# A change to a kernel

A Trainium2 kernel in raw Bass. Each change is traced through the code before it is run; then its result is given, and at the end why.

## The inputs

From the reference program:

~~~python
kernel_name = 'mk_gnn_preln_d1_gnn_r32_729cb2'
~~~

The reference program's inputs, by name, type and shape:

~~~text
x: float32 [3125, 160]
src: int32 [50000]
dst: int32 [50000]
edge_attr_4: float32 [50000, 4]
node_vec1: float32 [3125, 1]
L0_gnn_wm000: float32 [64, 1, 64]
L0_gnn_wm011: float32 [64, 1, 32]
L0_gnn_wm101: float32 [32, 1, 32]
L0_gnn_wm110: float32 [32, 1, 64]
L0_gnn_lm0: float32 [64, 64]
L0_gnn_lm1: float32 [32, 32]
L0_gnn_wu000: float32 [64, 64, 64]
L0_gnn_wu011: float32 [64, 32, 32]
L0_gnn_wu101: float32 [32, 64, 32]
L0_gnn_wu110: float32 [32, 32, 64]
L0_gnn_lu0: float32 [64, 64]
L0_gnn_lu1: float32 [32, 32]
~~~

## The kernel

This version passes the check below. Parts that the changes do not touch are left out, as marked.

~~~python
from contextlib import ExitStack
import numpy as np
import concourse.bass as bass
from concourse import mybir
def gnn_layer(nc, x, src, dst, edge_attr, wm000, wm011, wm101, wm110, lm0, lm1,
              wu000, wu011, wu101, wu110, lu0, lu1, out):
    f32, i32 = mybir.dt.float32, mybir.dt.int32
    ALU, ACT, AX = mybir.AluOpType, mybir.ActivationFunctionType, mybir.AxisListType
    N, D = x.shape
    E = src.shape[0]
    M0, M1 = lm0.shape[0], lm1.shape[0]
    V = 3 * M1
    P = 128
    NB = 25
    B = N // NB
    assert B * NB == N and B <= P and M0 + V == D
    NS = -(-NB // 2)
    REC = 6
    PP, T, W, SPLIT = 121, 16, 8, 2
    HT = T // 2
    LEN = PP * T
    assert (LEN + NS * (W - 1)) // W <= SPLIT * P
    NL = -(-E // LEN)
    EC = NL * T
    NHL = 2 * NL
# ... lines 26 to 30 left out
    NLP = NL + NL % 2
# ... lines 32 to 35 left out
    GT = 2
    GWIN = GT * P // W
    WINDOWS = min(NL * ((LEN + NS * (W - 1)) // W), (E + NL * NS * (W - 1)) // W)
    NG = (WINDOWS + NS * (GWIN - 1)) // GWIN
    NT = NG * GT
    DUMP = NG * GWIN
    NROW = DUMP + NL * SPLIT * P
    NJ = -(-NG // P)
    NSLOT = 8
    NPART = 2
    AHEAD = 2
    ZB, ZS, ZH, TW = D, 2 * D, 2 * D + M1, 2 * D + M1 + V
    ZW = TW + V
    GW = D + M1
# ... lines 50 to 57 left out
    TQ = 4
    HC = 16
    VA = M0 - 2 * HC
    VF = 16
    NTC = C0 - HC
    UL = P // M1
# ... lines 64 to 69 stand in the diff
    h_dram = nc.dram_tensor("h_dram", (N, D), f32, kind="Internal").ap()
    h0t_dram = nc.dram_tensor("h0t_dram", (NB, M0, B), f32, kind="Internal").ap()
    h1t_dram = nc.dram_tensor("h1t_dram", (NB, M1, 3, B), f32, kind="Internal").ap()
    rec_dram = nc.dram_tensor("rec_dram", (NROW, WREC), f32, kind="Internal").ap()
    gblk_dram = nc.dram_tensor("gblk_dram", (NJ, P), i32, kind="Internal").ap()
    SPLITS = ((0, 112), (112, B))
    ctx = ExitStack()
    with ctx:
        def sb(name, shape, dt=f32):
            return ctx.enter_context(nc.sbuf_tensor(name, shape, dt))
        def sem(name):
            return ctx.enter_context(nc.semaphore(name))
        hx_sb = sb("hx_sb", [B, NB, D])
        ident = sb("ident", [P, P])
        gblk_i = sb("gblk_i", [P, NJ * P], i32)
        s = {n: sem(n) for n in (
            "nodes_loaded", "src_loaded", "dst_loaded", "attrs_loaded", "zero_sent", "pads_set",
# ... lines 87 to 95 stand in the diff
        h_sb = eb("h_sb", [B, NB, D])
        src_i = eb("src_i", [PP, EC], i32)
        dst_i = eb("dst_i", [PP, EC], i32)
# ... lines 99 to 128 left out
        X2 = eb("X2", [PP, NL, 2, NS])
# ... lines 130 to 133 left out
        gsm_i = eb("gsm_i", [P, NJ], i32)
# ... lines 135 to 140 left out
        scattered = [sem(f"scattered{i}") for i in range(RING)]
# ... lines 142 to 150 left out
        qcol = eb("qcol", [P, SPLIT])
        dump = eb("dump", [P, NLP])
        gnum = eb("gnum", [P, NJ])
# ... lines 154 to 161 stand in the diff
        U1 = eb("U1", [V, 3 * V])
        cps = early.enter_context(nc.psum_tensor("count_prefix", [P, 2, 512], f32))
        psH = early.enter_context(nc.psum_tensor("psH", [P, 512], f32))
        psTab = early.enter_context(nc.psum_tensor("psTab", [P, 2, 512], f32))
        tab_stored = [sem(f"tab_stored{i}") for i in range(TABS)]
        n_small = []
        pconst = early.enter_context(nc.psum_tensor("psum_consts", [P, 512], f32))
        iw_ps = pconst[:, 0:P]
        ic_ps = pconst[:, P:P + NCOMBO]
# ... lines 171 to 182 stand in the diff
            @block.sync
            def _(sp):
                sp.wait_ge(s["pads_set"], 1)
                for r0, r1 in ((0, 112), (112, FULL)):
                    sp.dma_start(src_i[r0:r1, :], src[r0 * EC:r1 * EC].rearrange("(p t) -> p t", t=EC)
# ... lines 188 to 191 left out
                for r0, r1 in ((0, 112), (112, FULL)):
                    sp.dma_start(dst_i[r0:r1, :], dst[r0 * EC:r1 * EC].rearrange("(p t) -> p t", t=EC)
                                 ).then_inc(s["dst_loaded"], 16)
                    sp.dma_start(ea[r0:r1, :, :].rearrange("p t c -> p (t c)"),
                                 edge_attr[r0 * EC:r1 * EC, :].rearrange("(p t) c -> p (t c)", t=EC)
# ... lines 197 to 203 left out
                for r0, r1 in SPLITS:
                    sp.dma_start(hx_sb[r0:r1, :, :], xv[r0:r1, :, :]).then_inc(s["nodes_loaded"], 16)
# ... lines 206 to 214 left out
                for k in range(3):
                    rows = slice(k * M1, (k + 1) * M1)
                    for c, of in enumerate((lm1, wm101[:, 0, :], lu1)):
                        load_small(U1[rows, c * V + k * M1:c * V + (k + 1) * M1], of)
                n_small.append(len(small))
                sp.wait_ge(s["consts_made"], 17)
                sp.wait_ge(s["rows_spread"], 1)
                pieces = DUMP * WREC // (P * ZCOL)
# ... lines 223 to 239 stand in the diff
                        sp.dma_start(h1t_dram[b, :, k, :], h1T[k * M1:(k + 1) * M1, slot, :]).then_inc(h0T_stored[slot], 16)
# ... lines 241 to 256 stand in the diff
                pool.memset(src_i[r0:PP, TAIL:EC], NS * 2 * B).then_inc(s["pads_set"], 1)
                pool.memset(dst_i[r0:PP, TAIL:EC], 0).then_inc(s["pads_set"], 1)
                pool.memset(ea[r0:PP, TAIL:EC, :], 0.0).then_inc(s["pads_set"], 1)
# ... lines 260 to 285 left out
                row(zeros[:, :].rearrange("p (r f) -> p r f", f=REC)[:, :, 1], [[1, ZCOL // REC]], 0, ZSTEP
                    ).then_inc(s["rows_spread"], 1)
# ... lines 288 to 291 left out
                pool.tensor_tensor(U1[:, 2 * V:], U1[:, 2 * V:], ident[0:V, 0:V], ALU.add).then_inc(s["U_ready"], 1)
                def add_x(b):
                    pool.wait_ge(s["tab_copied"], b + 1)
                    pool.tensor_tensor(hx_sb[:, b, 0:M0].rearrange("p (i f) -> p i f", i=2),
                                       hx_sb[:, b, 0:M0].rearrange("p (i f) -> p i f", i=2),
                                       tab[:, b % TABS, 2 * D:512].rearrange("p (i f) -> p i f", f=M1)[:, 1:6:4, :],
                                       ALU.add).then_inc(s["x_added"], 1)
                    pool.tensor_tensor(hx_sb[:, b, M0:D].rearrange("p (u k) -> p u k", k=3),
                                       hx_sb[:, b, M0:D].rearrange("p (u k) -> p u k", k=3),
                                       tab[:, b % TABS, 2 * D + M0:3 * D].rearrange("p (k u) -> p u k", k=3),
                                       ALU.add).then_inc(s["x_added"], 1)
                for i in range(NL + LAG):
                    if i % 2 == 1 and i < NL:
# ... lines 305 to 308 left out
                        cs = slice(i * T, (i + 1) * T)
                        recs = recs_of(i).rearrange("p (t c f) -> p t c f", c=NCOMBO, f=REC)
                        pool.tensor_tensor(
                            recs, marks[:, i // 2 % 2, :, :].unsqueeze(3).broadcast_to([PP, T, NCOMBO, REC]),
                            rec[:, cs, None, :].broadcast_to([PP, T, NCOMBO, REC]), ALU.mult
# ... lines 314 to 329 left out
                for r in range(RING):
                    pool.wait_ge(scattered[r], 16 * SPLIT * ((NL - r + RING - 1) // RING))
            @block.scalar
            def _(act):
# ... lines 334 to 341 left out
                for part, c in ((U0[:, 0:M0], 1 / np.sqrt(M0)), (U0[:, M0:2 * M0 + M1], 1 / np.sqrt(FAN_M)),
                                (U0[:, 2 * M0 + M1:], 1 / np.sqrt(M0)), (U1[:, 0:V], 1 / np.sqrt(M1)),
                                (U1[:, V:2 * V], 1 / np.sqrt(FAN_M)), (U1[:, 2 * V:], 1 / np.sqrt(M1))):
                    act.activation(part, part, ACT.Copy, scale=float(c)).then_inc(s["U_scaled"], 1)
                act.wait_ge(s["nodes_loaded"], 32)
                for b in range(NB):
                    act.activation(h_sb[:, b, :], hx_sb[:, b, :], ACT.Copy, accum_out=sums_x[:, 0, b:b + 1]
                                   ).then_inc(s["means_ready"], 1)
                act.wait_ge(s["means_ready"], NB)
                act.activation(nrm[:, 0, :], sums_x[:, 0, :], ACT.Copy, scale=-1.0 / D).then_inc(s["means_ready"], 1)
                act.wait_ge(s["means_ready"], NB + 1)
                for b in range(NB):
                    act.activation(h_sb[:, b, :], hx_sb[:, b, :], ACT.Square, bias=nrm[:, 0, b:b + 1],
                                   accum_out=sums_x[:, 1, b:b + 1]).then_inc(s["squares_ready"], 1)
                act.wait_ge(s["squares_ready"], NB)
                act.wait_ge(s["consts_made"], 18)
# ... lines 358 to 368 stand in the diff
                    slot = b % 2
                    act.wait_ge(s["tab_ready"], b + 1)
# ... lines 371 to 373 left out
                    act.activation(tab[:, b % TABS, :], psTab[0:B, slot, :], ACT.Copy).then_inc(s["tab_copied"], 1)
# ... lines 375 to 386 left out
                def relu(b):
                    act.activation(h_sb[:, b, 0:M0], hx_sb[:, b, 0:M0], ACT.Relu, bias=nrm[:, 3, b:b + 1],
                                   scale=nrm[:, 2, b:b + 1]).then_inc(s["h_ready"], 1)
# ... lines 390 to 401 stand in the diff
                            copy_table(b - 1)
                        copy_turned(b)
                stage_list(NL - 1)
                copy_table(NB - 1)
            @block.tensor
            def _(pe):
                pe.wait_ge(s["consts_made"], 17)
                pe.wait_ge(s["counts_ready"], 1)
                for i in range(2):
                    part = cnt[:, i * HALF_L:(i + 1) * HALF_L, :].rearrange("p l b -> p (l b)")
                    cols = slice(i * 256, i * 256 + HALF_L * NS)
                    pe.matmul(cps[:, 1, cols], ones[0:PP, :], part, start=True, stop=True)
                    last = pe.matmul(cps[0:PP, 0, cols], lower[0:PP, 0:PP], part, start=True, stop=True)
                last.then_inc(s["prefix_ready"], 1)
                def sum_list(i):
# ... lines 417 to 423 left out
                    for t in range(T):
                        last = pe.matmul(psS[0:n, i % 2, 0:P], recs[:, t * n:(t + 1) * n], wins[:, t * P:(t + 1) * P],
                                         start=t == 0, stop=t == T - 1)
                    last.then_inc(s["lists_summed"], 1)
                def turn_block(b):
                    pe.wait_ge(s["h_ready"], 2 * b + 2)
                    if b > 0:
                        pe.wait_ge(s["hT_copied"], 2 * b)
                    pe.transpose(psH[0:V, 128:128 + B], h_sb[:, b, M0:D], ident[0:B, 0:B])
                    pe.transpose(psH[0:M0, 0:B], h_sb[:, b, 0:M0], ident[0:B, 0:B]).then_inc(s["h_turned"], 1)
                def multiply_block(b):
                    slot = b % 2
                    pe.wait_ge(s["hT_copied"], 2 * b + 2)
# ... lines 437 to 443 stand in the diff
                    pe.matmul(to[:, 3 * D:512], h0, U0[:, 3 * M0:], start=True, stop=True)
                    pe.matmul(thirds[:, :, M0:D], h1, U1[:, :].rearrange("p (i f) -> p i f", i=3),
                              start=True, stop=True).then_inc(s["tab_ready"], 1)
# ... lines 447 to 452 left out
                pe.wait_ge(s["ranked"], 1)
                for i in range(NL):
# ... lines 455 to 461 left out
                turn_list(NL - 1)
                multiply_block(NB - 1)
            @block.vector
            def _(dve):
# ... lines 466 to 480 left out
                link(dve.tensor_tensor(OH[:, :, :, :], iota_b[0:PP, None, None, :].broadcast_to([PP, HT, NHL, NS]),
                                       bv.rearrange("p h t -> p t h").unsqueeze(3).broadcast_to([PP, HT, NHL, NS]),
# ... lines 483 to 488 left out
                dve.tensor_tensor(cnt[:, 0:NL, :], c2[:, :, 0, :], c2[:, :, 1, :], ALU.add).then_inc(s["counts_ready"], 1)
# ... lines 490 to 506 left out
                dve.sem_inc(s["ranked"], 1)
# ... lines 508 to 510 left out
                def rank_lists(l0, l1):
                    h0, h1 = 2 * l0, 2 * l1
# ... lines 513 to 526 left out
                def place_windows():
# ... lines 528 to 554 left out
                    dve.sem_inc(s["places_ready"], 1)
# ... lines 556 to 559 left out
                    dve.tensor_scalar(gsm_i[:, :], gsm[:, :, NS], float(NS - 1), None, ALU.min
                                      ).then_inc(s["gblk_ready"], 1)
                def build_list(i):
# ... lines 563 to 568 left out
                    last = dve.tensor_tensor(wins, iw_ps[0:PP, None, :].broadcast_to([PP, T, P]),
                                             winh[:, cs].unsqueeze(2).broadcast_to([PP, T, P]), ALU.is_equal)
                    if i % 2 == 1:
                        last.then_inc(s["lists_built"], 1)
                        return
                    n[0] += 1
                    last.then_inc(s["v"], 1)
# ... lines 576 to 590 left out
                def norms():
                    dve.wait_ge(s["std_ready"], 1)
                    link(dve.reciprocal(nrm[:, 2, :], nrm[:, 1, :]))
                    dve.tensor_tensor(nrm[:, 3, :], nrm[:, 0, :], nrm[:, 2, :], ALU.mult).then_inc(s["norm_ready"], 1)
# ... lines 595 to 605 left out
        def lb(name, shape, dt=f32):
            return ctx.enter_context(nc.sbuf_tensor(name, shape, dt))
# ... lines 608 to 615 left out
        hs_in = [sem("hs_in0"), sem("hs_in1")]
        h0T_in = [sem("h0T_in0"), sem("h0T_in1")]
        hb_in = sem("hb_in")
        h1b_in = [sem("h1b_in0"), sem("h1b_in1")]
# ... lines 620 to 623 left out
        Z = sums.enter_context(nc.sbuf_tensor("Z", [P, NSLOT, GT, ZW], f32))
# ... lines 625 to 628 left out
        gp = sums.enter_context(nc.psum_tensor("G_part", [P, NPART, 512], f32))
        q = {n: sem(n) for n in (
            "numbers_made", "G_zeroed", "G_added", "one_hots", "products", "distances", "G_part_ready",
            "rv_step", "indices_made", "weights_loaded", "weights_scaled")}
        gathered = [sem(f"gathered{i}") for i in range(NSLOT)]
        assert NSLOT % NPART == 0
        LOADS = (0, 4, 16, 40, 80, 130, 180, NG)
        recs_loaded = [sem(f"recs_loaded{i}") for i in range(len(LOADS) - 1)]
# ... lines 637 to 639 left out
        def load_of(g):
            return [c for c in range(len(LOADS) - 1) if LOADS[c] <= g < LOADS[c + 1]][0]
        with sums, nc.Block() as block:
            @block.sync
            def _(sp):
                for c in range(len(LOADS) - 1):
                    g0, g1 = LOADS[c], LOADS[c + 1]
                    sp.dma_start(rec_all[:, g0 * GT:g1 * GT, :].rearrange("p (g j) f -> p g (j f)", j=GT),
                                 slots_of[:, g0:g1, :]).then_inc(recs_loaded[c], 16)
                wl = q["weights_loaded"]
                sp.dma_start(W110[:, :], wm110[:, 0, :]).then_inc(wl, 16)
                for i in range(2):
                    sp.dma_start(W0[i * M0:(i + 1) * M0, 0:HC, :],
                                 wu000[i * HC:(i + 1) * HC].rearrange("u v w -> v u w")).then_inc(wl, 16)
                sp.dma_start(W0[:, HC:C0, :],
                             wu000[2 * HC:M0].rearrange("u v w -> (u v) w").rearrange("(c p) w -> p c w", p=P)
# ... lines 656 to 662 left out
                hv = h_dram.rearrange("(b p) f -> p b f", p=B)
                for i in range(2):
                    sp.dma_start(hb[i * M0:(i + 1) * M0, :, :].rearrange("p u n -> p (u n)")[:, None, :],
                                 h0t_dram[0:1, i * HC:(i + 1) * HC, :].rearrange("b u n -> b (u n)")[None, :, :]
                                 .broadcast_to([M0, 1, HC * B])).then_inc(hb_in, 16)
                for f in range(2):
                    for i in range(UL):
                        sp.dma_start(h1b[i * M1:(i + 1) * M1, f * C1 // 2:(f + 1) * C1 // 2, :, :].rearrange("p c k n -> p (c k n)")[:, None, :],
                                     h1t_dram[0:1, i * C1 + f * C1 // 2:i * C1 + (f + 1) * C1 // 2].rearrange(
                                         "b c k n -> b (c k n)")[None, :, :].broadcast_to([M1, 1, C1 // 2 * 3 * B])
                                     ).then_inc(h1b_in[f], 16)
                for b in range(2):
                    for r0, r1 in SPLITS:
                        sp.dma_start(hs[r0:r1, b, :], hv[r0:r1, b, :]).then_inc(hs_in[b], 16)
# ... lines 677 to 679 left out
            def _(pool):
                pool.iota(nodes[:, :], pattern=[[1, 2 * B]], base=1, channel_multiplier=0,
                          allow_small_or_imprecise_dtypes=True).then_inc(q["numbers_made"], 1)
# ... lines 683 to 689 stand in the diff
                        t = g * GT + j
                        pool.indirect_dma_start(
                            Z[:, slot, j, 0:TW], None, table,
                            bass.IndirectOffsetOnAxis(ap=idx[:, t:t + 1], axis=0)).then_inc(gathered[slot], 16)
            @block.scalar
            def _(act):
                def make_indices(c):
                    act.wait_ge(recs_loaded[c], 16)
                    ts = slice(LOADS[c] * GT, LOADS[c + 1] * GT)
                    act.activation(idx[:, ts], rec_all[:, ts, 1], ACT.Copy).then_inc(q["indices_made"], 1)
# ... lines 700 to 703 left out
                act.wait_ge(q["numbers_made"], 2)
                for g in range(NG):
                    slot, turn = g % NSLOT, g // NSLOT
# ... lines 707 to 713 stand in the diff
                        act.activation(O[:, slot, j, :], nodes[:, :], ACT.Abs, bias=rec_all[:, g * GT + j, 0:1],
                                       scale=-1.0).then_inc(q["distances"], 1)
# ... lines 716 to 730 left out
            def _(pe):
                for g in range(NG):
# ... lines 733 to 737 left out
                    for i in range(2):
                        to = gp[0:B, slot % NPART, i * GW:(i + 1) * GW]
                        for j in range(GT):
                            of = O[:, slot, j, i * B:(i + 1) * B]
                            pe.matmul(to, of, Z[:, slot, j, 0:GW], start=j == 0, stop=False)
                            last = pe.matmul(to[:, M0:D], of, Z[:, slot, j, TW:ZW], start=False, stop=j == GT - 1)
                    last.then_inc(q["G_part_ready"], 1)
            @block.vector
            def _(dve):
                dve.memset(G[:, :, :], 0.0).then_inc(q["G_zeroed"], 1)
                dve.wait_ge(q["G_zeroed"], 1)
                def products(g):
# ... lines 750 to 756 stand in the diff
                    dve.tensor_tensor(zs[:, :, TW:ZW].rearrange("p j (k u) -> p j k u", k=3),
                                      zs[:, :, None, ZS:ZH].broadcast_to([P, GT, 3, M1]), vecs, ALU.mult
                                      ).then_inc(q["products"], 1)
                    for j in range(GT):
                        dve.scalar_tensor_tensor(Z[:, slot, j, 0:D], Z[:, slot, j, ZB:ZS], rec_all[:, g * GT + j, 5:6],
                                                 Z[:, slot, j, 0:D], ALU.mult, ALU.add).then_inc(q["products"], 1)
                    dve.wait_ge(q["rv_step"], g + 1)
                    dve.wait_ge(q["products"], (GT + 2) * g + GT + 1)
                    dve.tensor_reduce(zs[:, :, D:GW], rv[:, h, :, :, :].rearrange("p j k u -> p j u k"), AX.X, ALU.add
                                      ).then_inc(q["products"], 1)
                def add(g, at):
# ... lines 768 to 771 left out
                    dve.tensor_tensor(G[0:B, bass.ds(at, 1), :], G[0:B, bass.ds(at, 1), :],
                                      gp[0:B, part:part + 1, 0:2 * GW], ALU.add).then_inc(q["G_added"], 1)
                for g in range(AHEAD):
                    products(g)
                for g0 in range(0, NG, NSLOT):
                    m = min(NSLOT, NG - g0)
                    at = nc.values_load_multi_w_load_instructions(
                        gblk_i[0:1, g0:g0 + m], engines=[mybir.EngineType.DVE], min_val=0, max_val=NS - 1,
                        skip_runtime_bounds_check_because="VectorE made it as a count, clamped to NS - 1")[1]
# ... lines 781 to 785 left out
        def ub(name, shape):
            return up.enter_context(nc.sbuf_tensor(name, shape, f32))
        Gs = ub("Gs", [B, 2, GW])
        G_nodes = G[:, :, :].rearrange("p s (i f) -> p (s i) f", i=2)
        vT = ub("vT", [M1, 2, B])
        a1s = ub("a1_repeated", [B, 2, 3, P])
        a_sb = ub("agg", [B, 2, D])
        a00 = ub("a00", [B, 2, 2, M0])
        a0T = ub("a0T", [P, 2, B])
        pairsT = ub("pairsT", [P, 2, HC, B])
# ... lines 796 to 798 left out
        PT = ub("PT", [P, 2, TQ, B])
        sumT = ub("sumT", [P, 2, B])
        fold = ub("fold", [P, M0])
        prod = ub("prod", [B, 2, 3, M1, 2, M1])
        vsum = ub("vsum", [B, 2, 3, M1])
        res = ub("res", [B, 2, D])
        psA = up.enter_context(nc.psum_tensor("psA", [P, 2, 512], f32))
        psO = up.enter_context(nc.psum_tensor("psO", [P, 2, 512], f32))
        psT = up.enter_context(nc.psum_tensor("psT", [P, 2, 512], f32))
        psP = up.enter_context(nc.psum_tensor("psP", [P, 2, 512], f32))
        u = {n: sem(n) for n in (
            "block_staged", "preparing", "prepared", "T_ready", "T_used", "kinds_added", "vsum_ready", "scalars_ready", "vectors_ready", "pairs_by_vector", "pairs_by_pool", "rows_paired",
            "chunks_transposed", "chunks_copied", "chunks_summed", "res_stored",
            "loads_begun", "fold_made", "sums_copied", "out0_ready",
# ... lines 813 to 816 left out
        stored = [sem("stored0"), sem("stored1")]
# ... lines 818 to 840 left out
        def has(b):
            return not isinstance(b, int) or b < NB
        def pairs_free(b):
            return 1 if isinstance(b, int) and b == 0 else b * NQ - NQ + 2
        def vectors(a, slot):
            return a[:, slot, M0:D].rearrange("p (k u) -> p k u", k=3)
        with up, nc.Block() as block:
            @block.scalar
            def _(act):
                act.sem_inc(u["chunks_copied"], 2)
                act.sem_inc(u["prepared"], 1)
                act.sem_inc(u["rows_paired"], VF)
                def stage(b, slot):
                    act.activation(Gs[:, slot, :], G_nodes[0:B, bass.ds(b, 1), :].rearrange("p b f -> p (b f)"),
                                   ACT.Copy).then_inc(u["block_staged"], 1)
                    act.activation(a1s[:, slot, :, :].rearrange("p k (i v) -> p k i v", v=M1),
                                   G_nodes[0:B, bass.ds(b, 1), M0:D].rearrange("p b (k v) -> p (b k) v", v=M1)
                                   .unsqueeze(2).broadcast_to([B, 3, UL, M1]), ACT.Copy).then_inc(u["block_staged"], 1)
                def prepare(b, slot, part):
                    act.wait_ge(u["preparing"], 3 * b + 1 + part)
# ... lines 861 to 867 stand in the diff
                    elif part == 1:
                        copy(a_sb[:, slot, :], psA[0:B, 0, 0:D])
                        copy(a00[:, slot, :, :], psA[0:B, 0, None, 0:M0].broadcast_to([B, 2, M0]))
                    else:
                        copy(a0T[:, slot, :], psA[:, 1, 0:B])
                def pair(b, slot, r):
                    row = 2 * HC + r
# ... lines 875 to 881 left out
                def step(b, slot, nxt):
                    for c in range(NQ):
# ... lines 884 to 891 left out
                        if c == GT_AT - 1 and has(b + 2):
                            stage(b + 2, slot)
                        if c == GT_AT and has(b + 2):
# ... lines 895 to 899 left out
                for i in range(2):
                    half = slice(i * M0, (i + 1) * M0)
# ... lines 902 to 910 left out
            def _(pe):
                pe.sem_inc(u["chunks_summed"], 2)
                idn = ident[0:B, 0:B]
                def prepare(b, slot, part):
# ... lines 915 to 921 stand in the diff
                        pe.wait_ge(u["prepared"], NPREP * b + 2)
                        pe.matmul(psA[0:B, 0, 0:D], idn, Gs[:, slot, 0:D], start=True, stop=False)
# ... lines 924 to 929 stand in the diff
                    if not isinstance(b, int) or b > 0 or i > 0:
                        pe.wait_ge(u["T_used"], 4 * b + 2 * i)
                    pe.wait_ge(u["prepared"], NPREP * b + 6)
                    pe.wait_ge(h0T_in[slot], (b - slot) * 8 + 16)
                    outs = HM * M1 // 2
                    for part in range(2):
                        cols = slice(part * outs, (part + 1) * outs)
                        for kind in (1, 0):
                            rows = slice(0, M0) if kind else slice(M0, P)
                            of = a0T if kind else h0T_u
                            last = pe.matmul(psT[0:B, kind, cols], of[rows, slot, :],
                                             W1[rows, i * HM + part * HM // 2:i * HM + (part + 1) * HM // 2, :]
                                             .rearrange("p w u -> p (w u)"), start=True, stop=True)
                    last.then_inc(u["T_ready"], 1)
# ... lines 944 to 947 left out
                def step(b, slot):
                    nxt = b + 1 if has(b + 1) else None
                    pe.wait_ge(u["pairs_by_vector"], b + 1)
                    pe.wait_ge(u["scalars_ready"], b + 1)
                    chunks = iter(range(NSUM))
                    def sum_chunk(pairs_T, ch):
                        turn = next(chunks)
                        half = slice(turn % 2 * M0, (turn % 2 + 1) * M0)
                        return pe.matmul(psO[half, slot, 0:B], W0[:, ch, :], pairs_T,
                                         start=turn < 2, stop=turn >= NSUM - 2)
                    for c in range(NQ + 1):
                        if c < NQ:
                            pe.wait_ge(u["chunks_copied"], b * NQ + c + 1)
                            if isinstance(b, int) and b == 0 and 2 * TQ * c >= VA - VF:
                                pe.wait_ge(u["first_rows_paired"], 1)
                            else:
                                pe.wait_ge(u["rows_paired"], VA * b + 2 * TQ * (c + 1) + VF * (isinstance(b, int) and b == 0))
                            for m in range(TQ):
                                ch = c * TQ + m
                                last = pe.transpose(psP[:, c % 2, m * B:(m + 1) * B],
                                                    pairs[:, slot, ch * P:(ch + 1) * P], idn)
                            last.then_inc(u["chunks_transposed"], 1)
                        if c == AGG_AT and nxt is not None:
                            prepare(nxt, 1 - slot, 1)
# ... lines 972 to 978 stand in the diff
                        if nxt is not None and c == FIRST_AT:
                            products(nxt, 1 - slot, 0)
                        for ch in range(HC * c // (NQ + 1), HC * (c + 1) // (NQ + 1)):
# ... lines 982 to 985 left out
                        if c == 1 and (not isinstance(b, int) or b > 0):
                            fold_sums(b - 1, 1 - slot)
                        if c > 0:
                            pe.wait_ge(u["chunks_copied"], b * NQ + c + 2)
                            for m in range(TQ):
                                last = sum_chunk(PT[:, (c - 1) % 2, m, :], HC + (c - 1) * TQ + m)
                            last.then_inc(u["chunks_summed"], 1)
# ... lines 993 to 999 stand in the diff
                fold_sums(NB - 1, (NB - 1) % 2)
            @block.gpsimd
            def _(pool):
                def make_pairs(b, slot):
                    pool.wait_ge(u["prepared"], NPREP * b + 3)
                    for f in range(2):
                        pool.wait_ge(h1b_in[f], b * 64 + 64)
                        if f == 0:
                            pool.wait_ge(u["chunks_summed"], pairs_free(b))
                        cs = slice(f * C1 // 2, (f + 1) * C1 // 2)
                        pool.tensor_tensor(qT[:, slot, cs, :, :].rearrange("p c k n -> p c (k n)"),
                                           h1b[:, cs, :, :].rearrange("p c k n -> p c (k n)"),
                                           a1r[:, slot, None, :, :].rearrange("p c k n -> p c (k n)").broadcast_to([P, C1 // 2, 3 * B]),
# ... lines 1013 to 1024 stand in the diff
                                       ).then_inc(u["vectors_ready"], 1)
                def step(b, slot):
                    last = isinstance(b, int) and b == NB - 1
                    if not last:
                        make_pairs(b + 1, 1 - slot)
                    if not isinstance(b, int) or b > 1:
# ... lines 1031 to 1033 left out
                make_pairs(0, 0)
# ... lines 1035 to 1039 left out
            def _(dve):
                dve.sem_inc(u["scalars_ready"], 2)
                def make_pairs(b, slot):
                    dve.wait_ge(u["prepared"], NPREP * b + 6)
                    dve.wait_ge(hb_in, b * 32 + 32)
                    dve.wait_ge(u["chunks_summed"], pairs_free(b))
                    dve.tensor_tensor(pairsT[:, slot, :, :], hb[:, :, :],
                                      psA[:, 1, None, 0:B].broadcast_to([P, HC, B]),
                                      ALU.mult).then_inc(u["pairs_by_vector"], 1)
                def vector_products(b, slot, i):
                    dve.wait_ge(u["T_ready"], 2 * b + i + 1)
                    ws = slice(i * HM, (i + 1) * HM)
                    for kind in (1, 0):
# ... lines 1053 to 1059 stand in the diff
                            psT[0:B, kind, :].rearrange("p (w c) -> p w c", c=M1)[:, None, :, :].broadcast_to(
                                [B, 3, HM, M1]),
# ... lines 1062 to 1068 stand in the diff
                    dve.wait_ge(u["res_stored"], b + 1)
                    dve.tensor_tensor(res[:, slot, None, 0:M0], psO[0:B, slot, None, P:P + M0], hx_sb[:, at, 0:M0], ALU.add
                                      ).then_inc(u["scalars_ready"], 1)
# ... lines 1072 to 1083 stand in the diff
                                  hs[:, 0, M0 - VF:M0].unsqueeze(2).broadcast_to([B, VF, M0]),
                                  a_sb[:, 0, None, 0:M0].broadcast_to([B, VF, M0]), ALU.mult
                                  ).then_inc(u["first_rows_paired"], 1)
# ... lines 1087 to 1091 left out
            def _(sp):
                sp.sem_inc(u["res_stored"], 2)
                def load_hb(b):
                    for i in range(2):
                        rows = h0t_dram[bass.ds(b, 1), i * HC:(i + 1) * HC, :].rearrange("b u n -> b (u n)")
                        sp.dma_start(hb[i * M0:(i + 1) * M0, :, :].rearrange("p u n -> p (u n)")[:, None, :],
                                     rows[None, :, :].broadcast_to([M0, 1, HC * B])).then_inc(hb_in, 16)
                def load_h1b(b, f):
                    for i in range(UL):
                        rows = h1t_dram[bass.ds(b, 1), i * C1 + f * C1 // 2:i * C1 + (f + 1) * C1 // 2].rearrange("b c k n -> b (c k n)")
                        sp.dma_start(h1b[i * M1:(i + 1) * M1, f * C1 // 2:(f + 1) * C1 // 2, :, :].rearrange("p c k n -> p (c k n)")[:, None, :],
                                     rows[None, :, :].broadcast_to([M1, 1, C1 // 2 * 3 * B])).then_inc(h1b_in[f], 16)
                def load_h(b, slot):
                    for r0, r1 in SPLITS:
                        sp.dma_start(hs[r0:r1, slot, None, :],
                                     h_dram.rearrange("(b p) f -> p b f", p=B)[r0:r1, bass.ds(b, 1), :]
# ... lines 1108 to 1111 left out
                def store(b, slot):
                    sp.wait_ge(u["scalars_ready"], b + 3)
                    sp.sem_inc(u["loads_begun"], 1)
                    sp.wait_ge(u["vectors_ready"], b + 1)
# ... lines 1116 to 1121 stand in the diff
                    if has(b + 2):
                        for f in range(2):
# ... lines 1124 to 1142 stand in the diff
                sp.wait_ge(u["pairs_by_vector"], 1)
                load_hb(1)
                step(0, 0)
                from_third(sp, step)
                store(NB - 2, (NB - 2) % 2)
                store(NB - 1, (NB - 1) % 2)
# ... lines 1149 to 1166 left out
~~~

## The check

Each version is built for the chip and then run in the instruction-level simulator with its race detector on. The run must end, and the outputs must be finite and agree with the reference within bounds. A version can fail by a data race, a semaphore race, a deadlock, NaN or inf, wrong values, a read of memory that it has not written, or a refusal by the build. The simulator fills memory that was never written with NaN and refuses most reads of bytes that still belong to an earlier tile. The race detector takes semaphore waits and drains, with what follows from them, as order. Queue order serves between TensorE's matmuls and transposes, except in the row-tile case below; on another engine it does not order a compute instruction's write after an earlier compute instruction's read, whatever the distance. It also counts as data races, when nothing orders them, two engines on one PSUM bank and 32-partition quadrant, reads included; two matmuls from different row tiles of one tiling mode into one bank and quadrant; and two Pool instructions in which different Q7 cores both read or both write the same 16 partitions, the cores being counted from each operand's start partition. A wait on an engine's compute instruction covers its earlier compute instructions. Most reads of SBUF or PSUM bytes last written under another tensor's name are refused, padding included.

## Change 1, to the kernel above

~~~diff
--- before.py
+++ after.py
@@ -64,6 +64,7 @@
     QC = 3 * C1
     NSUM = HC + QC + NTC
     HM = M1 // 2
+    WP = M1 - 4
     NQ = NTC // TQ
     assert 2 * M0 == P and NQ * TQ == NTC and VA % (2 * TQ) == 0 and VF % (2 * TQ) == 0
     table = nc.dram_tensor("table", (N, TW), f32, kind="Internal").ap()
@@ -87,9 +88,10 @@
             "consts_made", "psum_consts", "v", "blocks_ready",
             "counts_ready", "prefix_ready", "rec_made", "places_ready",
             "lists_built", "combos_marked", "products_by_pool_built", "lists_summed", "sums_copied_out", "lists_turned", "lists_staged", "means_ready", "squares_ready", "std_ready",
-            "norm_ready", "h_ready", "h_stored", "gblk_ready", "gblk_stored", "gblk_loaded", "ranked", "rows_spread",
+            "norm_ready", "h_ready", "h_stored", "vectors_stored", "gblk_ready", "gblk_stored", "gblk_loaded", "ranked", "rows_spread",
             "U_zeroed", "U_loaded", "U_scaled", "U_ready", "h_turned", "hT_copied", "tab_ready", "tab_copied", "x_added")}
-        h0T_stored = [sem(f"h0T_stored{i}") for i in range(2)]
+        TURNS = 4
+        h0T_stored = [sem(f"h0T_stored{i}") for i in range(TURNS)]
         early = ExitStack()
         def eb(name, shape, dt=f32):
             return early.enter_context(nc.sbuf_tensor(name, shape, dt))
@@ -154,8 +156,8 @@
         sums_x = eb("sums_x", [B, 2, NB])
         eps = eb("eps", [B, 1])
         nrm = eb("nrm", [B, 4, NB])
-        hT = eb("hT", [M0, 2, B])
-        h1T = eb("h1T", [V, 2, B])
+        hT = eb("hT", [M0, TURNS, B])
+        h1T = eb("h1T", [V, TURNS, B])
         TABS = 4
         tab = eb("tab", [B, TABS, 512])
         U0 = eb("U0", [M0, 3 * M0 + M1])
@@ -171,12 +173,16 @@
         MASK0 = 256
         mask_ps = pconst[:, MASK0:MASK0 + T * NCOMBO]
         psS = early.enter_context(nc.psum_tensor("list_sums", [P, 2, 512], f32))
-        FIRST_RELU = 1
+        FIRST_RELUS = 4
+        FIRST_TURNS = (1, 6)
         def relus_after(i):
-            return [b for b in range(NB) if FIRST_RELU + b // 2 == i]
+            return [b for b in range(FIRST_RELUS, NB) if (b - FIRST_RELUS) // 2 == i]
         BOUNDS = (0, 6, 13, 20, NL)
         def turned_after(i):
-            return [b for b in range(NB) if 2 + b * (NL - 2) // NB == i]
+            if i < 2:
+                return list(range(FIRST_TURNS[0] * i, FIRST_TURNS[i]))
+            rest = NB - FIRST_TURNS[1]
+            return [FIRST_TURNS[1] + k for k in range(rest) if 2 + k * (NL - 3) // rest == i]
         def added_after(i):
             return [b - 1 for b in turned_after(i - 2) if b > 0]
         with early, nc.Block() as block:
@@ -223,17 +229,14 @@
                 sp.dma_start(rec_dram[0:DUMP, :].rearrange("t c -> (t c)").rearrange(
                     "(p r f) -> p r f", p=P, f=ZCOL),
                     zeros[:, None, :].broadcast_to([P, pieces, ZCOL])).then_inc(s["zero_sent"], 16)
-                sp.wait_ge(s["gblk_ready"], 1)
-                sp.dma_start(gblk_dram.rearrange("j p -> p j"), gsm_i[:, :], allow_slow_non_contiguous=True
-                             ).then_inc(s["gblk_stored"], 16)
-                sp.wait_ge(s["gblk_stored"], 16)
-                sp.dma_start(gblk_i[0:1, :], gblk_dram.rearrange("j p -> (j p)").rearrange("(o n) -> o n", o=1)
-                             ).then_inc(s["gblk_loaded"], 16)
-                sp.wait_ge(s["gblk_loaded"], 16)
                 hv = h_dram.rearrange("(b p) f -> p b f", p=B)
                 tv = table.rearrange("(b p) f -> p b f", p=B)
                 for b in range(NB):
-                    slot = b % 2
+                    slot = b % TURNS
+                    sp.wait_ge(s["h_ready"], 2 * b + 2)
+                    for r0, r1 in SPLITS:
+                        sp.dma_start(hv[r0:r1, b, :], h_sb[r0:r1, b, :]).then_inc(s["h_stored"], 16)
+                        sp.dma_start(tv[r0:r1, b, ZH:TW], h_sb[r0:r1, b, M0:D]).then_inc(s["vectors_stored"], 16)
                     sp.wait_ge(s["hT_copied"], 2 * b + 2)
                     sp.dma_start(h0t_dram[b, :, :], hT[:, slot, :]).then_inc(h0T_stored[slot], 16)
                     for k in range(3):
@@ -241,16 +244,21 @@
                     sp.wait_ge(s["tab_copied"], b + 1)
                     for r0, r1 in SPLITS:
                         sp.dma_start(tv[r0:r1, b, 0:ZH], tab[r0:r1, b % TABS, 0:ZH]).then_inc(tab_stored[b % TABS], 16)
-                    if b == 12:
-                        sp.wait_ge(s["h_ready"], 2 * NB)
-                        for r0, r1 in SPLITS:
-                            sp.dma_start(hv[r0:r1, :, :], h_sb[r0:r1, :, :]).then_inc(s["h_stored"], 16)
-                            sp.dma_start(tv[r0:r1, :, ZH:TW], h_sb[r0:r1, :, M0:D]).then_inc(s["h_stored"], 16)
-                sp.wait_ge(s["h_stored"], 64)
+                    if b == 13:
+                        sp.wait_ge(s["gblk_ready"], 1)
+                        sp.dma_start(gblk_dram.rearrange("j p -> p j"), gsm_i[:, :], allow_slow_non_contiguous=True
+                                     ).then_inc(s["gblk_stored"], 16)
+                    if b == 15:
+                        sp.wait_ge(s["gblk_stored"], 16)
+                        sp.dma_start(gblk_i[0:1, :], gblk_dram.rearrange("j p -> (j p)").rearrange("(o n) -> o n", o=1)
+                                     ).then_inc(s["gblk_loaded"], 16)
+                sp.wait_ge(s["gblk_loaded"], 16)
+                sp.wait_ge(s["h_stored"], 32 * NB)
+                sp.wait_ge(s["vectors_stored"], 32 * NB)
                 for i in range(TABS):
                     sp.wait_ge(tab_stored[i], 32 * ((NB + TABS - 1 - i) // TABS))
-                for i in range(2):
-                    sp.wait_ge(h0T_stored[i], 64 * ((NB + 1 - i) // 2))
+                for i in range(TURNS):
+                    sp.wait_ge(h0T_stored[i], 64 * ((NB + TURNS - 1 - i) // TURNS))
             @block.gpsimd
             def _(pool):
                 r0 = FULL // 32 * 32
@@ -358,11 +366,11 @@
                 act.activation(nrm[:, 1, :], sums_x[:, 1, :], ACT.Sqrt, bias=eps[:, 0:1], scale=1.0 / D
                                ).then_inc(s["std_ready"], 1)
                 def copy_turned(b):
-                    slot = b % 2
+                    slot = b % TURNS
                     act.wait_ge(s["h_turned"], b + 1)
-                    if b >= 2:
-                        act.wait_ge(s["tab_ready"], b - 1)
-                        act.wait_ge(h0T_stored[slot], 64 * (b // 2))
+                    if b >= TURNS:
+                        act.wait_ge(s["tab_ready"], b - TURNS + 1)
+                        act.wait_ge(h0T_stored[slot], 64 * (b // TURNS))
                     act.activation(hT[:, slot, :], psH[0:M0, 0:B], ACT.Copy).then_inc(s["hT_copied"], 1)
                     act.activation(h1T[:, slot, :], psH[0:V, 128:128 + B], ACT.Copy).then_inc(s["hT_copied"], 1)
                 def copy_table(b):
@@ -390,12 +398,14 @@
                     act.activation(h_sb[:, b, M0:D].rearrange("p (k u) -> p u k", k=3),
                                    hx_sb[:, b, M0:D].rearrange("p (u k) -> p u k", k=3), ACT.Relu,
                                    bias=nrm[:, 3, b:b + 1], scale=nrm[:, 2, b:b + 1]).then_inc(s["h_ready"], 1)
+                act.wait_ge(s["norm_ready"], 1)
+                for b in range(FIRST_RELUS):
+                    relu(b)
                 for i in range(NL):
                     copy_sums(i)
                     if i > 0:
                         stage_list(i - 1)
                     for b in relus_after(i):
-                        act.wait_ge(s["norm_ready"], 1)
                         relu(b)
                     for b in turned_after(i):
                         if b > 0:
@@ -437,7 +447,7 @@
                     pe.wait_ge(s["U_ready"], 2)
                     if b >= 2:
                         pe.wait_ge(s["tab_copied"], b - 1)
-                    h0, h1, to = hT[:, slot, :], h1T[:, slot, :], psTab[0:B, slot, :]
+                    h0, h1, to = hT[:, b % TURNS, :], h1T[:, b % TURNS, :], psTab[0:B, slot, :]
                     thirds = to[:, 0:3 * D].rearrange("p (i f) -> p i f", i=3)
                     pe.matmul(thirds[:, :, 0:M0], h0, U0[:, 0:3 * M0].rearrange("p (i f) -> p i f", i=3),
                               start=True, stop=True)
@@ -683,7 +693,8 @@
                 pool.memset(one[:, :], 1.0).then_inc(q["numbers_made"], 1)
                 for g in range(NG):
                     slot, turn = g % NSLOT, g // NSLOT
-                    pool.wait_ge(q["indices_made"], load_of(g) + 1)
+                    if g in LOADS:
+                        pool.wait_ge(q["indices_made"], load_of(g) + 1)
                     if turn > 0:
                         pool.wait_ge(q["G_part_ready"], g - NSLOT + 1)
                     for j in range(GT):
@@ -707,7 +718,8 @@
                     for c in range(2, len(LOADS) - 1):
                         if g + 10 == LOADS[c]:
                             make_indices(c)
-                    act.wait_ge(recs_loaded[load_of(g)], 16)
+                    if g in LOADS:
+                        act.wait_ge(recs_loaded[load_of(g)], 16)
                     if turn > 0:
                         act.wait_ge(q["G_part_ready"], g - NSLOT + 1)
                     for j in range(GT):
@@ -750,7 +762,8 @@
                     slot, turn, h = g % NSLOT, g // NSLOT, g % 2
                     zs = Z[:, slot, :, :]
                     vecs = rec_all[:, g * GT:(g + 1) * GT, 2:5].unsqueeze(3).broadcast_to([P, GT, 3, M1])
-                    dve.wait_ge(recs_loaded[load_of(g)], 16)
+                    if g in LOADS:
+                        dve.wait_ge(recs_loaded[load_of(g)], 16)
                     dve.wait_ge(gathered[slot], 16 * GT * (turn + 1))
                     dve.tensor_tensor(rv[:, h, :, :, :], zs[:, :, ZH:TW].rearrange("p j (k u) -> p j k u", k=3),
                                       vecs, ALU.mult).then_inc(q["rv_step"], 1)
@@ -861,7 +874,7 @@
                     def copy(dst, of):
                         act.activation(dst, of, ACT.Copy).then_inc(u["prepared"], 1)
                     if part == 0:
-                        copy(vT[:, slot, :], psA[0:M1, 1, 0:B])
+                        copy(vT[:, slot, :], psA[0:M1, 0, 256:256 + B])
                         if not isinstance(b, int) or b > 1:
                             act.wait_ge(u["pairs_by_pool"], 2 * b - 2)
                         copy(a1r[:, slot, :, :].rearrange("p k n -> p (k n)"), psA[:, 1, P:P + 3 * B])
@@ -915,7 +928,7 @@
                     if part == 0:
                         pe.wait_ge(u["block_staged"], 2 * b + 2)
                         pe.wait_ge(u["prepared"], NPREP * b + 1)
-                        pe.transpose(psA[0:M1, 1, 0:B], Gs[:, slot, D:GW], idn)
+                        pe.transpose(psA[0:M1, 0, 256:256 + B], Gs[:, slot, D:GW], idn)
                         for k in range(3):
                             last = pe.transpose(psA[:, 1, P + k * B:P + (k + 1) * B], a1s[:, slot, k, :], idn)
                     elif part == 1:
@@ -924,6 +937,8 @@
                         last = pe.matmul(psA[0:B, 0, 0:M0], vT[:, slot, :], W110[:, :], start=False, stop=True)
                     else:
                         pe.wait_ge(u["prepared"], NPREP * b + 5)
+                        if not isinstance(b, int) or b > 0:
+                            pe.wait_ge(u["pairs_by_vector"], b)
                         last = pe.transpose(psA[:, 1, 0:B], a00[:, slot, :, :].rearrange("p i v -> p (i v)"), idn)
                     last.then_inc(u["preparing"], 1)
                 def products(b, slot, i):
@@ -972,7 +987,6 @@
                         if c == A0T_AT and nxt is not None:
                             prepare(nxt, 1 - slot, 2)
                         if c == GT_AT and has(b + 2):
-                            pe.wait_ge(u["pairs_by_vector"], b + 2)
                             prepare(b + 2, slot, 0)
                         if c == SECOND_AT:
                             products(b, slot, 1)
@@ -993,7 +1007,6 @@
                 for part in range(3):
                     prepare(0, 0, part)
                 products(0, 0, 0)
-                pe.wait_ge(u["pairs_by_vector"], 1)
                 prepare(1, 1, 0)
                 pe.wait_ge(u["fold_made"], 2)
                 from_second(pe, step)
@@ -1013,12 +1026,12 @@
                                            ALU.mult).then_inc(u["pairs_by_pool"], 1)
                 def add_kinds(b, slot, i):
                     pool.wait_ge(u["T_used"], 4 * b + 2 * i + 2)
-                    ws = slice(i * HM, (i + 1) * HM)
+                    ws = slice(HM, WP) if i else slice(0, HM)
                     pool.tensor_tensor(prod[:, slot, :, ws, 0, :], prod[:, slot, :, ws, 0, :], prod[:, slot, :, ws, 1, :], ALU.add
                                        ).then_inc(u["kinds_added"], 1)
                 def finish_vectors(b, slot):
                     pool.wait_ge(u["res_stored"], b + 1)
-                    pool.wait_ge(u["vsum_ready"], b + 1)
+                    pool.wait_ge(u["vsum_ready"], 2 * b + 2)
                     pool.tensor_tensor(res[:, slot, None, M0:D].rearrange("p b (u k) -> p b u k", k=3),
                                        vsum[:, slot, :, :].rearrange("p k u -> p u k")[:, None, :, :],
                                        hx_sb[:, bass.ds(b, 1), M0:D].rearrange("p b (u k) -> p b u k", k=3), ALU.add
@@ -1053,7 +1066,7 @@
                         if kind:
                             dve.wait_ge(hs_in[slot], (b - slot) * 16 + 32)
                             if not isinstance(b, int) or b > 1:
-                                dve.wait_ge(u["vsum_ready"], b - 1)
+                                dve.wait_ge(u["vsum_ready"], 2 * b - 2)
                         of = vectors(hs if kind else a_sb, slot)
                         dve.tensor_tensor(
                             prod[:, slot, :, ws, kind, :],
@@ -1062,7 +1075,14 @@
                             of.unsqueeze(2).broadcast_to([B, 3, HM, M1]), ALU.mult).then_inc(u["T_used"], 1)
                 def vector_sums(b, slot):
                     dve.wait_ge(u["kinds_added"], 2 * b + 2)
-                    dve.tensor_reduce(vsum[:, slot, :, :], prod[:, slot, :, :, 0, :], AX.X, ALU.add).then_inc(u["vsum_ready"], 1)
+                    dve.tensor_reduce(vsum[:, slot, :, 0:WP], prod[:, slot, :, 0:WP, 0, :], AX.X, ALU.add).then_inc(u["vsum_ready"], 1)
+                def own_sums(b, slot):
+                    dve.wait_ge(u["T_used"], 4 * b + 4)
+                    if not isinstance(b, int) or b > 1:
+                        dve.wait_ge(u["vectors_ready"], b - 1)
+                    dve.tensor_reduce(vsum[:, slot, :, WP:M1],
+                                      prod[:, slot, :, WP:M1, :, :].rearrange("p k w i c -> p k w (i c)"),
+                                      AX.X, ALU.add).then_inc(u["vsum_ready"], 1)
                 def finish(b, slot):
                     at = bass.ds(b, 1)
                     dve.wait_ge(u["out0_ready"], b + 1)
@@ -1072,12 +1092,13 @@
                 def step(b, slot):
                     last = isinstance(b, int) and b == NB - 1
                     vector_products(b, slot, 0)
-                    if not last:
-                        make_pairs(b + 1, 1 - slot)
-                    vector_products(b, slot, 1)
                     if not isinstance(b, int) or b > 0:
                         vector_sums(b - 1, 1 - slot)
                         finish(b - 1, 1 - slot)
+                    vector_products(b, slot, 1)
+                    own_sums(b, slot)
+                    if not last:
+                        make_pairs(b + 1, 1 - slot)
                 make_pairs(0, 0)
                 dve.wait_ge(hs_in[0], 32)
                 dve.tensor_tensor(pairs[:, 0, (VA - VF) * M0:VA * M0].rearrange("p (u v) -> p u v", v=M0),
@@ -1116,6 +1137,7 @@
                     sp.sem_inc(u["loads_begun"], 1)
                     for r0, r1 in SPLITS:
                         sp.dma_start(out_v[r0:r1, bass.ds(b, 1), :], res[r0:r1, slot, None, :]).then_inc(stored[slot], 16)
+                def stored_block(b, slot):
                     sp.wait_ge(stored[slot], (b - slot) * 16 + 32)
                     sp.sem_inc(u["res_stored"], 1)
                 def step(b, slot):
@@ -1124,19 +1146,22 @@
                             sp.wait_ge(u["pairs_by_pool"], 2 * b + 3 + f)
                             sp.sem_inc(u["loads_begun"], 1)
                             load_h1b(b + 2, f)
-                        sp.wait_ge(u["pairs_by_vector"], b + 2)
-                        sp.sem_inc(u["loads_begun"], 1)
-                        load_hb(b + 2)
                         sp.wait_ge(u["T_ready"], 2 * b + 2)
                         sp.sem_inc(u["loads_begun"], 1)
                         load_h0T(b + 2, slot)
+                    if not isinstance(b, int) or b > 1:
+                        store(b - 2, slot)
+                    if has(b + 2):
                         sp.wait_ge(u["rows_paired"], b * VA + VA)
                         sp.sem_inc(u["loads_begun"], 1)
                         sp.wait_ge(u["T_used"], 4 * b + 3)
                         sp.sem_inc(u["loads_begun"], 1)
                         load_h(b + 2, slot)
+                        sp.wait_ge(u["pairs_by_vector"], b + 2)
+                        sp.sem_inc(u["loads_begun"], 1)
+                        load_hb(b + 2)
                     if not isinstance(b, int) or b > 1:
-                        store(b - 2, slot)
+                        stored_block(b - 2, slot)
                 for f in range(2):
                     sp.wait_ge(u["pairs_by_pool"], 1 + f)
                     load_h1b(1, f)
~~~

### Trace

1. Hunks in order.
   - `WP = M1 - 4`.
   - New semaphore `vectors_stored`; `TURNS = 4`, so four `h0T_stored`; `hT` and `h1T` grow from 2 to 4 slots.
   - `FIRST_RELUS`, `FIRST_TURNS`, `relus_after` and `turned_after` are redrawn.
   - Sync, first block: `gblk` stores move into the block loop at b = 13 and 15. `h_sb` is stored block by block, with new end waits.
   - `copy_turned` and `multiply_block` use `b % TURNS`. Four relus come before the list loop.
   - `if g in LOADS` thins waits on `indices_made` and `recs_loaded`.
   - The `vT` transpose moves from `psA[0:M1, 1, 0:B]` to `psA[0:M1, 0, 256:256 + B]`. Part 2 of PE `prepare` gains a `pairs_by_vector` wait. Two PE waits on `pairs_by_vector` before part 0 are removed.
   - `add_kinds` is narrowed to `WP`, `own_sums` is added, and `vsum_ready` counts 2 per block.
   - VectorE's `step` is reordered; Sync's store is split into `store` and `stored_block`, and `load_hb` moves later.

2. Sizes. `to[:, 3 * D:512]` receives `U0[:, 3 * M0:]`, of width M1, so 3D + M1 = 512. `2 * M0 == P` gives M0 = 64; with D = 64 + 3·M1, M1 = 32, V = 96, D = 160, GW = 192, WP = 28, HM = 16. The a1s transposes end at P + 3B ≤ 512, so B ≤ 128 fits.

3. Turn slots. Can `hT` slot 0 be rewritten by b = 4 too early? `act.wait_ge(s["tab_ready"], b - TURNS + 1)` asks 1, so block 0's matmuls have ended. `h0T_stored[0]` must reach 64·1, which is one hT DMA plus three h1T DMAs at 16 each. The last waits, 64·((25 + 3 − i)//4), give 7 uses for slot 0 and 6 for the others. This closes.

4. Turn schedule. `turned_after(0)` is [0] and `turned_after(1)` is [1..5]; relus 0 to 3 come first and `relus_after(0)` = [4, 5], so sources exist. A different question is `added_after(1)`: it calls `turned_after(-1)`, where `-1 < 2` returns `range(-1, FIRST_TURNS[-1])` = [-1..5]. Filtered, this gives blocks 0..4, and `added_after(3)` gives 0..4 again. A call with i = 1 would add those tables into `hx_sb` twice and run `x_added` ahead of the table reuse. The calling lines in the Pool loop are left out, so this stays possible and unproven.

5. Per-block stores. `sp.wait_ge(s["h_ready"], 2 * b + 2)` precedes each `h_sb` DMA. Columns ZH:TW and 0:ZH of `table` are disjoint. Each block gives 32 to each semaphore, and the end waits ask `32 * NB` of both. This closes. `gblk_loaded` is still waited for before the block ends, and `gblk_stored` before the dependent load.

6. `if g in LOADS`. Pool, ScalarE and VectorE each walk g upward; g = 0, 4, 16 and so on are the first users of each load, and that engine's earlier wait holds afterwards. This closes.

7. New sums. `own_sums` waits `T_used` 4b + 4 (both kinds, both halves) and reads w 28..31. Pool's second `add_kinds` writes only 16..27, so they are disjoint. `vector_sums` reads 0..27 after `kinds_added` 2b + 2. Order of `vsum_ready`: own(0) = 1, own(1) = 2 in step 1 after vector_sums(0). Per VectorE's `step`: step 0 gives own(0) = 1; step 1 gives vector_sums(0) = 2, own(1) = 3; step 2 gives vector_sums(1) = 4. So 2b + 2 for b = 0 means both parts of block 0. The first listing in this step was wrong in putting own(1) at 2; the counts just traced replace it. This closes.

8. The new `vT` place. Does it meet a ScalarE read in bank 0? Each block makes five `prepared` increments: vT, a1r, a_sb, a00, a0T; the initial increment is 1. Part 0 waits `NPREP * b + 1`, so all copies of earlier blocks are over. Part 1 waits `NPREP * b + 2`, so vT has been copied before the aggregation writes bank 0. The matmul group there begins with `start=True` and is not interleaved with the transpose. This closes.

9. Bank 1 after the removed waits. Part 0 still does `pe.transpose(psA[:, 1, P + k * B:P + (k + 1) * B], a1s[:, slot, k, :], idn)`, which writes bank 1 on all four quadrants. VectorE's `make_pairs` reads `psA[:, 1, None, 0:B]`, the same 2 KiB bank on the same 128 partitions. The columns are disjoint, but the Trainium skill's PSUM page says that two engines on one bank and quadrant collide whatever the columns, and that the guard must be by bank.

10. What orders them at the start? PE runs parts 0 to 2 of block 0, `products(0, 0, 0)`, then `prepare(1, 1, 0)`. VectorE runs `make_pairs(0, 0)` once `prepared` ≥ 6 and `hb_in` ≥ 32. PE's part 0 for block 1 waits `block_staged` ≥ 4 and `prepared` ≥ 5·1 + 1 = 6, both ScalarE counts. The removed `pe.wait_ge(u["pairs_by_vector"], 1)` was the wait on VectorE's read. `products(0, 0, 0)` skips `T_used` and waits only `prepared` 6 and `h0T_in`. Both engines' `prepared` waits are met by the same a0T copy, and neither waits for the other.

11. Does the added wait cover it? `pe.wait_ge(u["pairs_by_vector"], b)` stands in part 2 only, before the write of 0:B, and is skipped for block 0. It comes after part 0 in every block. Could VectorE be held behind part 0 instead? `make_pairs(0, 0)` waits for block 0's a0T, for `hb_in`, and for `chunks_summed` ≥ 1, met by the initial `pe.sem_inc(u["chunks_summed"], 2)`. None of these follows block 1's part 0.

12. A middle trip, step b. PE at `GT_AT` calls `prepare(b + 2, slot, 0)`, and the wait `pairs_by_vector` b + 2 before it is gone. VectorE now puts `make_pairs(b + 1, ...)` last in its step, after `own_sums`. PE's `products(b + 1, ..., 0)` waits `T_used` 4b + 4, which precedes that read on VectorE, so it gives no cover. The same unordered pair recurs in each step.

13. Forecast. The surest fault is the PSUM bank 1 conflict between TensorE's a1s transposes for block 1 and VectorE's read in `make_pairs(0, 0)`. It needs no left-out caller, and no printed wait orders it. The negative index in `added_after` is possible and would itself bring unordered table reuse or doubled sums, but its call is unseen. A data race is forecast.

Verdict before the run: it fails with a data race (chance of passing: 4 in 100).

### Result

The version failed with a data race.

~~~text
PsumBankConflict: PSUM bank conflict (core 0): PE WRITE(psA) and the earlier DVE READ(psA) both use PSUM bank 1, partitions 0-31, and nothing orders them: the earlier instruction is DVE instruction #1470 and engine PE is only synchronized with DVE instructions through #1469.
Prior Instruction I-12972 : DVE TensorTensor wait:S[chunks_summed]>=1 out=[dt.float32@pairsT_set:[[4000, 128], [1, 2000]]] in=[dt.float32@hb_set:[[2000, 128], [1, 2000]], dt.float32@psA_set+512:[[1024, 128], [0, 16], [1, 125]]] op=AluOpType.mult  update:S[pairs_by_vector]++1
Current Instruction I-12107 :  PE Matmult out=[dt.float32@psA_set+640:[[1024, 128], [1, 125]]] in=[dt.float32@ident_set:[[128, 125], [1, 125]], dt.float32@a1_repeated_set+384:[[768, 125], [1, 128]]] start_tensor_calc=True stop_tensor_calc=True is_transpose=True tile_size=(128, 128) tile_position=(0, 0) 
~~~

## Trying a fix

Steps 9 to 12 found this. DVE #1470 is `make_pairs(0, 0)` reading `psA_set+512`; PE's block 1 transpose writes `psA_set+640`, bank 1. VectorE can read the identical `a0T` copy from SBUF, which its `prepared` wait covers; restored waits could meet the later `make_pairs` in a deadlock.

~~~diff
--- before.py
+++ after.py
@@ -1058,5 +1058,5 @@
                     dve.wait_ge(u["chunks_summed"], pairs_free(b))
                     dve.tensor_tensor(pairsT[:, slot, :, :], hb[:, :, :],
-                                      psA[:, 1, None, 0:B].broadcast_to([P, HC, B]),
+                                      a0T[:, slot, None, :].broadcast_to([P, HC, B]),
                                       ALU.mult).then_inc(u["pairs_by_vector"], 1)
                 def vector_products(b, slot, i):
~~~

VectorE no longer touches `psA`, so PE shares its banks only with ScalarE, ordered by `prepared` and `preparing`. The new hazard is the rewrite of an `a0T` slot two blocks later; part 2's `pairs_by_vector` wait, passed on by `preparing`, puts it after the read. No space or count changes. The remaining risks are hidden ones: step 4's negative index and later stages that the stopped run never reached. Chance of passing: 82 in 100.

The patched version passed the check.

The run passed, so the SBUF operand is a cure: VectorE leaves bank 1 and no order is added. Given up is nothing of the change; PE's part 0 stays free of `pairs_by_vector`. That restored waits could deadlock rests on left-out values of `GT_AT` and `SECOND_AT`, and was not tried. It concerns only the wait inside PE's `step`: the opening wait for `pairs_by_vector` 1 needs only `make_pairs(0, 0)`, which waits for nothing that PE issues after that point. Step 4's doubt, named in the forecast, caused no fault that the check sees. The patched version was not run on a chip.

## Why change 1 failed

The rule is the checker's, and the Trainium skill's PSUM page agrees: two engines on one PSUM bank and quadrant need order, whatever the columns. In the passing kernel, `pe.wait_ge(u["pairs_by_vector"], 1)` before `prepare(1, 1, 0)`, and its counterpart with b + 2 in PE's `step`, held the transposes back until VectorE's read had ended. On a chip an overlap would raise `PSUM_COLLISION` and spoil reads, by the same page; not run there.

The trace in hindsight. The forecast was right. Steps 9 to 11 decided it. Step 12 is false in "recurs in each step": PE calls `prepare(b + 2, slot, 0)` only when `has(b + 2)`, so with NB = 25 that leaves at most steps 0 to 22, besides the opening call. The step also missed an order in the other direction. VectorE's `make_pairs(b + 1, ...)` now follows `vector_products(b, slot, 1)`, which waits for `T_ready` 2b + 2 from PE's `products(b, slot, 1)` at `SECOND_AT`. If `GT_AT` is not above `SECOND_AT`, PE's part 0 for block b + 2 is earlier in its queue, so that wait puts the read after it and the pair is ordered. Only with `GT_AT` above `SECOND_AT` does the pair recur. The values are left out, and the message names only the opening pair. Step 7 corrected its own count in place.

Step 4's doubt about `added_after(1)` rested on left-out calling lines. Its arithmetic holds, giving blocks 0 to 4 twice. The patched version keeps those functions and passes, so as called there they cause no fault the check sees.

To carry over. When a cross-engine wait before a PSUM access is removed, list every other engine still reading or writing any column of that bank and quadrant, and find the remaining waits that order each such access, before or after.
